# Gated cross-attention and routed feed-forward layer over 32 query blocks

A Trainium2 kernel in raw Bass, and a series of changes to it. Each change is traced through the code, then its result is given.

Every engine walks the same list of named stages for each step k from -3 to 35 and runs only the branches it owns, with blocks at different phases in one step: projections for block k+2, scores for k, exponentials for k-1, feed-forward for the group of block k-4. Many operands are split into high and low F32R parts, and PE sums three products in `exact`. ACT writes the high parts `KHI` and `QHI`, DVE writes `KLO` and `QLO`, Pool converts `CTRAW` into the two-slot `CT`, and DMAs issued mainly by SP copy the parts into the row blocks of `KS` and `QS` that PE reads for the scores. Nothing orders the engines but explicit semaphore waits whose thresholds mostly come from `count`, `group`, `turn` and `group_turn`; a threshold that is not positive is dropped by `held` or `past`.

## The inputs

The reference program's inputs, by name, type and shape:

~~~text
x: float32 [32, 112, 256]
ctx_1024: float32 [32, 375, 256]
g_xattn: float32 [1]
g_ffn: float32 [1]
L0_xattn_wq: float32 [256, 256]
L0_xattn_bq: float32 [256]
L0_xattn_wk: float32 [256, 256]
L0_xattn_bk: float32 [256]
L0_xattn_wv: float32 [256, 256]
L0_xattn_bv: float32 [256]
L0_xattn_wo: float32 [256, 256]
L0_xattn_bo: float32 [256]
L0_ffn_router_w: float32 [256, 8]
L0_ffn_w1: float32 [256, 1024]
L0_ffn_b1: float32 [1024]
L0_ffn_w2: float32 [1024, 256]
L0_ffn_b2: float32 [256]
~~~

## The kernel

This version passes the check below. Parts that the changes do not touch are left out, as marked.

~~~python
from contextlib import ExitStack
import concourse.bass as bass
from concourse import mybir
F32 = mybir.dt.float32
F32R = mybir.dt.float32r
ALU = mybir.AluOpType
ACT = mybir.ActivationFunctionType
AX = mybir.AxisListType
NB, SQ, D = 32, 112, 256
SK = 375
SKP = SK + 1
NH, DH = 16, 16
NPAIR = NH // 2
FF, NE = 1024, 8
GB = 2
NG = NB // GB
TOK = GB * SQ
DC = D // 128
FC = FF // 128
KC, KN = 3, SK // 3
SCALE = float(DH) ** -0.5
EPS = 1e-5
LAG = 4
RING = 4
VW = DH + 1
HR = 3
W2_PART = 2
def stages(text):
    out, head = [], 0
    for word in text.split():
        name, _, i = word.partition(".")
        if name == "s":
            i, head = head, head + 1
        out.append((name, int(i or 0)))
    return out
ORDER = [stages(text) for text in (
    """m km cl xl ct mt s k.0 x2t s k.1 l1 s n1 up.0 s up.1 lo.0 n2 up.2 lo.1 s up.3 lo.2 up.4 lo.3 s up.5
       lo.4 up.6 lo.5 s up.7 lo.6 xn s rt lo.7 st.0 s rx xt st.1 v.0 st.2 s st.3 q.0 st.4 s q.1 st.5 s st.6
       wo st.7 s st.8 s v.1 st.9 s st.10 s st.11 v.2 pv.0 pv.1 pv.2 pv.3 au""",
    """m qm km cl ol ct mt s k.0 n1 s k.1 rw.0 s n2 rw.1 v.0 rw.2 s v.1 s rw.3 wo s st.0 rw.4 s st.1 rw.5
       dh.0 rw.6 st.2 s rw.7 st.3 s dn.0 st.4 s st.5 s dh.1 st.6 s st.7 dn.1 st.8 s st.9 s s st.10 s st.11
       v.2 pv.0 pv.1 pv.2 pv.3 au x2n xb""")]
SPECIAL = {k: stages(text) for k, text in (
    (-2, """l1 wk wq ct.1 cl.1 lw1 xn xt q.0 q.1 wv k.0 k.1 qa tg v.0 v.1 v.2"""),
    (-1, """w1 qm km.1 ct.1 cl.1 v.0 v.1 v.2 k.0 k.1 km"""),
    (0, """l1 ct.1 on.1 cl.1 wl km s s s xn s s xt s s k.0 s s k.1 s q.0 s q.1 s s s s s v.0 v.1 v.2 ct on"""),
    (1, """m cl.1 qm.0 km xl.1 lw2.0 ol mt s k.0 s k.1 qb s n1 s v.0 s v.1 s v.2 s s s st.0 s st.1 s st.2 s st.3
       s st.4 s st.5 s st.6 s st.7 st.8 st.9 st.10 st.11 pv.0 pv.1 pv.2 pv.3 au ct on bo xb.1 xb"""),
    (2, """m cl.1 km lw2.1 cl xl mt s k.0 l1 s k.1 s n1 s n2 s w2.0 s wr s xn s ct on st.0 s xt st.1 v.0 st.2 s
       st.3 q.0 st.4 s q.1 st.5 s st.6 wo st.7 s st.8 s v.1 st.9 s st.10 s st.11 v.2 w2.1 pv.0 pv.1 pv.2
       pv.3 au"""),
    (3, """m lw2.2 qm lw2.3 km cl ol ct mt s k.0 n1 s k.1 s n2 v.0 s v.1 s wo w2.2 s st.0 s st.1 st.2 s st.3 s
       st.4 s st.5 s st.6 s st.7 s st.8 s st.9 s s w2.3 st.10 st.11 v.2 pv.0 pv.1 pv.2 pv.3 au x2n xb"""),
    (4, """m km cl xl ct mt s k.0 s x2t s k.1 l1 s n1 up.0 s up.1 lo.0 n2 up.2 lo.1 s up.3 lo.2 up.4 lo.3 s up.5
       lo.4 up.6 lo.5 s up.7 lo.6 xn s rt lo.7 st.0 s rx xt st.1 v.0 st.2 s st.3 q.0 st.4 s q.1 st.5 s st.6
       wo st.7 s st.8 s v.1 st.9 s st.10 st.11 v.2 pv.0 pv.1 pv.2 pv.3 au"""),
    (-3, """"""),
    (32, """m mt x2t n1 up.0 up.1 lo.0 up.2 lo.1 n2 up.3 lo.2 up.4 lo.3 up.5 lo.4 up.6 lo.5 up.7 lo.6 rt lo.7
       st.0 rx st.1 wo st.2 rw.0 rw.1 st.3 rw.2 rw.3 dh.0 st.4 rw.4 rw.5 st.5 rw.6 st.6 rw.7 st.7 dn.0 st.8
       st.9 st.10 st.11 pv.0 pv.1 pv.2 pv.3 au"""),
    (33, """n1 dh.1 n2 wo x2n dn.1 ol"""),
    (34, """x2t up.0 up.1 lo.0 up.2 lo.1 up.3 lo.2 up.4 lo.3 up.5 lo.4 up.6 lo.5 up.7 lo.6 rt rx lo.7"""),
    (35, """rw.0 rw.1 rw.2 rw.3 rw.4 rw.5 rw.6 rw.7 dh.0 dh.1 dn.0 dn.1 ol"""),
)}
def banks(order):
    users = [x for x in order if x[0] in ("k", "v", "wo", "up", "q", "dh")]
    of = {stage: n % 2 for n, stage in enumerate(users)}
    return of | {("dn", i): p for (op, i), p in of.items() if op == "dh"}
class At:
    def __init__(self, it, k):
        self.it, self.k = it, k
        self.j = k % GB
        self.ring = k % RING
        self.par = k % 2
        self.gpar = (k // GB) % 2
        self.gquad = (k // GB) % 4
        self.order = SPECIAL.get(k, ORDER[self.j])
        self.banks = banks(self.order)
        self.exists = not isinstance(it, int) or 0 <= k < NB
    def shift(self, d):
        return At(self.it, self.k + d)
    def count(self, per, off=0):
        return self.it * (8 * per) + self.k * per + off
    def turn(self, per):
        return (self.k // 2 + 1) * per
    def group_turn(self, per):
        return (self.k // GB // 2 + 1) * per
    def group(self, per=1, off=0):
        return self.it * (8 // GB * per) + (self.k // GB) * per + off
def past(value):
    return not isinstance(value, int) or value > 0
def held(engine, passed, *waits):
    for s, v in waits:
        if past(v):
            engine.wait_ge(s, v)
            engine.sem_inc(passed, 1)
def build(nc, x, ctxT, g_xattn, g_ffn, wq, bq, wk, bk, wv, bv, wo, bo, wr, w1, b1, w2, b2, out):
    with ExitStack() as ctx:
        def sb(name, shape, dt=F32):
            return ctx.enter_context(nc.sbuf_tensor(name, shape, dt))
        def ps(name):
            return ctx.enter_context(nc.psum_tensor(name, [128, 512], F32))
        def sem(name):
            return ctx.enter_context(nc.semaphore(name))
        WQ = [sb("WQ_HI", [128, DC, D], F32R), sb("WQ_LO", [128, DC, D], F32R)]
        WK = [sb("WK_HI", [128, DC, D], F32R), sb("WK_LO", [128, DC, D], F32R)]
        WV = [sb("WV_HI", [128, DC, D], F32R), sb("WV_LO", [128, DC, D], F32R)]
        WO = sb("WO", [128, DC, D])
        WR = sb("WR", [128, DC, NE])
# ... lines 110 to 112 left out
        BQ = sb("BQ", [128, DC])
        BK = sb("BK", [128, DC])
        B1 = sb("B1", [128, FC])
        BV = sb("BV", [KN, D])
        BO = sb("BO", [SQ, D])
        B2 = sb("B2", [SQ, D])
        GATE = sb("GATE", [128, 2])
        TG = sb("TG", [128, 2])
        IDENT = sb("IDENT", [128, 128])
        MHALF = sb("MHALF", [SQ, GB])
        X = sb("X", [SQ, 4, GB, D])
        CTRAW = sb("CTRAW", [128, DC, SK])
        CT = [sb("CT_HI", [128, 2, DC, SKP], F32R), sb("CT_LO", [128, 2, DC, SKP], F32R)]
# ... lines 126 to 129 left out
        XN = sb("XN", [SQ, GB, D])
        XT = [sb("XT_HI", [128, DC, TOK], F32R), sb("XT_LO", [128, DC, TOK], F32R)]
        QHI = sb("QHI", [128, DC, TOK], F32R)
        QLO = sb("QLO", [128, DC, TOK], F32R)
        QS = sb("QS", [128, NH, RING * SQ], F32R)
        KHI = sb("KHI", [128, DC, SK], F32R)
        KLO = sb("KLO", [128, DC, SK], F32R)
        KS = sb("KS", [128, RING, NPAIR, SKP], F32R)
        VA = sb("VA", [KN, RING, KC, NH, VW])
        NEGM = sb("NEGM", [SQ, 2, NH])
        MHI = sb("MHI", [NH, SQ], F32R)
        MLO = sb("MLO", [NH, SQ], F32R)
        PROBS = sb("PROBS", [128, KC * NH * SQ])
        AU = sb("AU", [128, 4 * SQ])
        RINV = sb("RINV", [SQ, 4, 4])
        AN = sb("AN", [SQ, 4, 4, DH])
        ANT = sb("ANT", [128, DC, SQ])
# ... lines 147 to 151 left out
        HG = sb("HG", [128, HR, TOK])
        HT = [sb("HT_HI", [128, FC, TOK], F32R), sb("HT_LO", [128, FC, TOK], F32R)]
        LG = sb("LG", [SQ, GB, NE])
        SORTED = sb("SORTED", [SQ, GB, NE])
        DIFF = sb("DIFF", [SQ, GB, NE])
        ER = sb("ER", [SQ, GB, NE])
        ZR = sb("ZR", [SQ, 4, GB])
        PR = sb("PR", [SQ, GB, 2])
        WN = sb("WN", [SQ, GB, 2])
        WS = sb("WS", [SQ, GB])
        WT = sb("WT", [SQ, GB])
        S_BANK = [ps("S0"), ps("S1")]
        T_BANK = [ps("T0"), ps("T1")]
        P_BANK = [ps("P0"), ps("P1")]
        OT = ps("OT")
        TR = ps("TR")
# ... lines 168 to 186 left out
        ct_hi_done = sem("ct_hi_done")
        ct_lo_done = sem("ct_lo_done")
        pool_zeroed = sem("pool_zeroed")
        dve_zeroed = sem("dve_zeroed")
# ... lines 191 to 203 left out
        q_ready = sem("q_ready")
        qhi_done = sem("qhi_done")
        qlo_done = sem("qlo_done")
        qhi_moved = [sem("qhi_moved0"), sem("qhi_moved1")]
        qlo_moved = [sem("qlo_moved0"), sem("qlo_moved1")]
# ... lines 209 to 259 left out
        KHI_MOVES, KLO_MOVES = 2 * 4 * 16, 4 * 16
        QHI_MOVES, QLO_MOVES = 2 * 2 * 4 * 16, 2 * 4 * 16
        N_PROJ = 1 + 2
        N_REST = 1 + 2 + 2
        TURNED = TR[:, 0:DC * TOK].rearrange("p (c n) -> p c n", c=DC)
        B2W = XN[:, 0, :]
        PT = PROBS[:, :].rearrange("p (k n) -> p k n", k=KC)
        def raw(first, chunks, width):
            return PROBS[:, first:first + chunks * width].rearrange("p (c n) -> p c n", c=chunks)
        W1_IN, WK_IN, WV_IN, WQ_IN = raw(0, DC, FF), raw(DC * FF, DC, D), raw(DC * (FF + D), DC, D), raw(DC * (FF + 2 * D), DC, D)
        W2_IN = HG[:, :, :].rearrange("p r n -> p (r n)")[:, 0:W2_PART * D].rearrange("p (c n) -> p c n", c=W2_PART)
        def w2_part(i):
            return slice(W2_PART * i, min(W2_PART * (i + 1), FC))
        SPLIT = {"wk": (WK_IN, WK, wk_loaded, wk_split), "wq": (WQ_IN, WQ, wq_loaded, wq_split),
                 "wv": (WV_IN, WV, wv_loaded, wv_split), "w1": (W1_IN, W1, w1_loaded, w1_split)}
        block = ctx.enter_context(nc.Block())
        def run(engine, step):
            for k in range(-3, NB + LAG):
                step(At(0, k))
        def move_q(engine, g, row):
            cols = slice(GB * g.gpar * SQ, GB * (g.gpar + 1) * SQ)
            part, moved = (QLO, qlo_moved) if row == 2 else (QHI, qhi_moved)
            for hh in range(2):
                for p in range(4):
                    r0, c0 = 32 * row + DH * hh, 64 * hh + DH * p
                    engine.dma_start(QS[r0:r0 + DH, 2 * p + hh:NH:8, cols].bitcast(F32),
                                     part[c0:c0 + DH, :, :].bitcast(F32)).then_inc(moved[g.gpar], 16)
        def move_k(engine, b, row):
            part, moved = (KLO, klo_moved) if row == 1 else (KHI, khi_moved)
            for p in range(4):
                engine.dma_start(KS[32 * row:32 * row + 32, b.ring, p:NPAIR:4, 0:SK].bitcast(F32),
                                 part[32 * p:32 * p + 32, :, :].bitcast(F32)).then_inc(moved[b.par], 16)
        @block.sync
        def _(sp):
            def load(dst, src, loaded):
                sp.dma_start(dst, src).then_inc(loaded, 16)
# ... lines 296 to 306 left out
            def at(first, n):
                return slice(first, first + n) if isinstance(first, int) else bass.ds(sp.snap(first), n)
            def step(b):
                for op, i in b.order:
                    q = b.shift(-i)
                    nxt, nn, n4 = q.shift(1), q.shift(2), q.shift(4)
                    prv, ng, pg = q.shift(-1), q.shift(GB), q.shift(-LAG)
                    if op == "lw1":
                        load(W1_IN, w1.rearrange("(c p) n -> p c n", p=128), w1_loaded)
                    if op == "lw2":
                        part = w2_part(i)
                        if i:
                            sp.wait_ge(w2_split, 2 * i)
                        load(W2_IN[:, 0:part.stop - part.start, :],
                             w2[part.start * 128:part.stop * 128].rearrange("(c p) n -> p c n", p=128), w2_loaded)
                    if op == "wl":
                        load(B1[:, :], b1, rest_loaded)
                        load(BO[:, :], bo.partition_broadcast(SQ), rest_loaded)
                        load(B2[:, :], b2.partition_broadcast(SQ), rest_loaded)
                        for dst, src in ((WO, wo), (WR, wr)):
                            load(dst[:, :, :], src.rearrange("(c p) n -> p c n", p=128), rest_loaded)
                    if op == "m" and prv.exists:
                        cols = slice(prv.ring * SQ, (prv.ring + 1) * SQ)
                        held(sp, sp_passed, (mhi_done, prv.count(1, 1)))
                        sp.dma_start(QS[96:97, :, cols].bitcast(F32), MHI[:, :].bitcast(F32)).then_inc(m_loaded, 16)
                        held(sp, sp_passed, (mlo_done, prv.count(1, 1)))
                        sp.dma_start(QS[97:98, :, cols].bitcast(F32), MLO[:, :].bitcast(F32)).then_inc(m_loaded, 16)
                    if op == "qm" and nxt.exists:
                        held(sp, sp_passed, (qhi_done, nxt.group(DC, DC)), (st_ready, q.group(12 * GB)))
                        if nxt.k == 0:
                            sp.wait_ge(pool_zeroed, 3)
                            sp.wait_ge(dve_zeroed, 5)
                        move_q(sp, nxt, 0)
                        if nxt.k >= 2 * GB:
                            move_q(sp, nxt, 1)
                            held(sp, sp_passed, (qlo_done, nxt.group(DC, DC)))
                            move_q(sp, nxt, 2)
                    if op == "km" and nn.exists:
                        held(sp, sp_passed, (st_ready, nn.count(12, -36)), (khi_done, nn.count(2, 2)))
                        move_k(sp, nn, 0)
                        move_k(sp, nn, 2)
                        held(sp, sp_passed, (klo_done, nn.count(2, 2)))
                        move_k(sp, nn, 1)
                    if op == "cl" and n4.exists:
                        src = ctxT[n4.k:n4.k + 1].rearrange("o p (c n) -> (o p) c n", c=DC)
                        held(sp, sp_passed, (ct_lo_done, n4.count(1)))
                        sp.dma_start(CTRAW[:, :, :], src).then_inc(ct_loaded, 16)
                    if op == "xl" and q.exists and q.shift(2 * GB).exists:
                        src = x[at(q.group(GB, 2 * GB), GB)].rearrange("j q d -> q j d")
                        held(sp, sp_passed, (x1_done, q.group(GB, -GB)), (xn_done, q.group(GB, GB)))
                        sp.dma_start(X[:, q.shift(2 * GB).gquad, :, :], src).then_inc(x_loaded[q.gpar], 16)
                    if op == "ol" and pg.exists:
                        dst = out[at(pg.group(GB), GB)].rearrange("j q d -> q j d")
                        held(sp, sp_passed, (y_done, pg.group(GB, 2 * GB)))
                        sp.dma_start(dst, X1[:, pg.gpar, :, :]).then_inc(out_stored, 16)
# ... lines 362 to 364 left out
        def _(pool):
# ... lines 366 to 375 left out
            def rstd(mv, ve, res, ve_sem, res_sem, n):
                pool.tensor_scalar(ve[:, :], mv[:, :, 1], EPS, None, ALU.add).then_inc(ve_sem, 1)
                pool.wait_ge(ve_sem, n)
                pool.tensor_tensor(res[:, :], ve[:, :], MHALF[:, :], ALU.pow).then_inc(res_sem, 1)
            def step(b):
                ng, lg, pg = b.shift(GB), b.shift(-GB), b.shift(-LAG)
                for op, i in b.order:
                    if op == "bo":
                        pool.wait_ge(tanh_done, 1)
                        pool.wait_ge(rest_loaded, 16 * N_REST)
                        pool.tensor_scalar(BO[:, :], BO[:, :], TG[0:SQ, 0:1], None, ALU.mult).then_inc(bo_done, 1)
                        pool.wait_ge(bo_done, 1)
                    if op == "ct" and b.shift(3 - i).exists:
                        n3 = b.shift(3 - i)
                        held(pool, pool_passed, (v_ready, n3.shift(-2).count(3, 3)), (ct_loaded, n3.count(16, 16)))
                        pool.tensor_copy(CT[0][:, n3.par, :, 0:SK], CTRAW[:, :, :]).then_inc(ct_hi_done, 1)
                        pool.wait_ge(ct_hi_done, n3.count(1, 1))
                        pool.tensor_tensor(CT[1][:, n3.par, :, 0:SK], CTRAW[:, :, :],
                                           CT[0][:, n3.par, :, 0:SK].bitcast(F32), ALU.subtract).then_inc(ct_lo_done, 1)
                        converted[0] = n3.k + 1
                    if op == "on":
                        slot = b.k + 1 - i
                        pool.wait_ge(ct_lo_done, converted[0])
                        pool.memset(KS[96:98, slot, :, :].bitcast(F32), 1.0).then_inc(ones_done, 1)
                        pool.wait_ge(ones_done, slot + 1)
                    if op == "lo" and pg.exists:
# ... lines 402 to 406 left out
                        pool.tensor_tensor(HT[1][:, i, :], HG[:, i % HR, :], HT[0][:, i, :].bitcast(F32),
                                           ALU.subtract).then_inc(htlo_done, 1)
                    if op == "l1" and ng.exists:
                        held(pool, pool_passed, (mv1_done, ng.group(GB, GB)))
                        rstd(MV1[:, :], VE1, RSTD1, ve1_done, rstd1_done, ng.group(1, 1))
# ... lines 412 to 414 left out
                    if op == "rw" and i == 7 and pg.exists:
                        for t in range(GB):
# ... lines 417 to 419 left out
                            pool.tensor_tensor(X1[:, pg.gpar, t, :], X1[:, pg.gpar, t, :], B2W,
                                               ALU.add).then_inc(x1b_done, 1)
                    if op == "xb" and b.shift(1 - 2 * i).exists:
                        nxt = b.shift(1 - 2 * i)
                        held(pool, pool_passed, (xn_done, nxt.group(GB, GB)))
                        pool.tensor_tensor(X[:, nxt.gquad, :, :], X[:, nxt.gquad, :, :],
                                           BO[:, :].unsqueeze(1).to_broadcast([SQ, GB, D]), ALU.add).then_inc(xb_done, 1)
            run(pool, step)
        @block.scalar
        def _(act):
            def step(b):
                nn, prv, pp2 = b.shift(2), b.shift(-1), b.shift(-2)
                ng, pg = b.shift(GB), b.shift(-LAG)
                if b.k == 3:
                    act.wait_ge(rest_loaded, 16 * N_REST)
                for stage in b.order:
                    op, i = stage
                    bank = P_BANK[b.banks.get(stage, 0)]
                    if op in SPLIT:
                        raw_in, parts, loaded, split = SPLIT[op]
                        act.wait_ge(loaded, 16)
                        act.activation(parts[0][:, :, :], raw_in, ACT.Copy).then_inc(split, 1)
                    if op == "w2":
                        part = w2_part(i)
                        act.wait_ge(w2_loaded, 16 * (i + 1))
                        act.activation(W2[0][:, part, :], W2_IN[:, 0:part.stop - part.start, :],
                                       ACT.Copy).then_inc(w2_split, 1)
                    if op in ("qa", "qb"):
                        group = ng if op == "qa" else b.shift(1)
                        act.wait_ge(pool_zeroed, 3)
                        act.wait_ge(dve_zeroed, 5)
                        act.wait_ge(qhi_done, group.group(DC, DC))
                        move_q(act, group, 1)
                        act.wait_ge(qlo_done, group.group(DC, DC))
                        move_q(act, group, 2)
                    if op == "tg":
                        act.wait_ge(proj_loaded, 16 * N_PROJ)
                        act.activation(TG[:, :], GATE[:, :], ACT.Tanh).then_inc(tanh_done, 1)
                    if op == "mt" and prv.exists:
                        act.wait_ge(mt_ready, prv.count(1, 1))
                        if past(prv.count(32)):
                            act.wait_ge(m_loaded, prv.count(32))
                        act.activation(MHI[:, :], TR[0:NH, 0:SQ], ACT.Copy).then_inc(mhi_done, 1)
                    if op == "k" and nn.exists:
                        if nn.k == 0:
                            act.wait_ge(bias_loaded, 32)
                        act.wait_ge(k_ready, nn.count(2, i + 1))
                        if nn.k > 0:
                            last = nn.shift(-1)
                            act.wait_ge(khi_moved[last.par], last.turn(KHI_MOVES))
                        act.activation(KHI[:, i, :], bank[:, 0:SK], ACT.Identity,
                                       bias=BK[:, i:i + 1]).then_inc(khi_done, 1)
                    if op == "xt" and ng.exists:
                        act.wait_ge(xt_ready, ng.group(1, 1))
                        if pg.exists:
                            act.wait_ge(lg_ready, pg.group(1, 1))
                        act.activation(XT[0][:, :, :], TURNED, ACT.Copy).then_inc(xthi_done, 1)
                    if op == "q" and ng.exists:
# ... lines 478 to 480 left out
                        if ng.k > 0:
                            last = ng.shift(-GB)
                            act.wait_ge(qhi_moved[last.gpar], last.group_turn(QHI_MOVES))
                        act.activation(QHI[:, i, :], bank[:, 0:TOK], ACT.Identity,
                                       bias=BQ[:, i:i + 1]).then_inc(qhi_done, 1)
                    if op == "st" and prv.exists:
                        pp, k = i // KC, i % KC
                        if prv.k == 0 and i == 0:
# ... lines 489 to 493 left out
                        act.activation(PT[0:KN, k, pp * 4 * SQ:(pp + 1) * 4 * SQ], T_BANK[i % 2][0:KN, 0:4 * SQ],
                                       ACT.Exp, scale=SCALE).then_inc(exp_done, 1)
                    if op == "au" and prv.exists:
                        act.wait_ge(pv_done, prv.count(4, 4))
                        if past(prv.count(1)):
                            act.wait_ge(ot_turned, prv.count(1))
                        act.activation(AU[:, :], OT[:, 0:4 * SQ], ACT.Copy).then_inc(au_done, 1)
                    if op == "n2" and pp2.exists:
                        act.wait_ge(an_turned, pp2.count(1, 1))
                        if past(pp2.count(1)):
# ... lines 504 to 522 left out
        def _(dve):
# ... lines 524 to 533 left out
            def step(b):
                nn, prv, pp2 = b.shift(2), b.shift(-1), b.shift(-2)
                ng, lg, pg = b.shift(GB), b.shift(-GB), b.shift(-LAG)
                for stage in b.order:
                    op, i = stage
                    bank = P_BANK[b.banks.get(stage, 0)]
                    if op in SPLIT:
                        raw_in, parts, _, split = SPLIT[op]
                        dve.wait_ge(split, 1)
                        dve.tensor_tensor(parts[1][:, :, :], raw_in, parts[0][:, :, :].bitcast(F32),
                                          ALU.subtract).then_inc(split, 1)
                    if op == "w2":
                        part = w2_part(i)
                        dve.wait_ge(w2_split, 2 * i + 1)
                        dve.tensor_tensor(W2[1][:, part, :], W2_IN[:, 0:part.stop - part.start, :],
                                          W2[0][:, part, :].bitcast(F32), ALU.subtract).then_inc(w2_split, 1)
                    if op == "tg":
                        dve.wait_ge(tanh_done, 1)
                    if op == "wr":
                        dve.wait_ge(rest_loaded, 16 * N_REST)
                        dve.tensor_copy(WR2[:, :, 0, :], WR[:, :, :]).then_inc(wr_split, 1)
                        dve.wait_ge(wr_split, 1)
                        dve.tensor_tensor(WR2[:, :, 1, :], WR[:, :, :], WR2[:, :, 0, :].bitcast(F32),
                                          ALU.subtract).then_inc(wr_split, 1)
                    if op == "mt" and prv.exists:
                        dve.wait_ge(mhi_done, prv.count(1, 1))
                        if past(prv.count(32)):
# ... lines 561 to 569 left out
                    if op == "k" and nn.exists:
# ... lines 571 to 573 left out
                        if nn.k > 0:
                            last = nn.shift(-1)
                            dve.wait_ge(klo_moved[last.par], last.turn(KLO_MOVES))
                        dve.scalar_tensor_tensor(out=KLO[:, i, :], in0=bank[:, 0:SK], scalar=BK[:, i:i + 1],
                                                 in1=KHI[:, i, :].bitcast(F32), op0=ALU.add,
                                                 op1=ALU.subtract).then_inc(klo_done, 1)
                    if op == "q" and ng.exists:
                        if ng.k == 0:
                            dve.wait_ge(bias_loaded, 32)
                        dve.wait_ge(qhi_done, ng.group(DC, i + 1))
                        if ng.k > 0:
                            last = ng.shift(-GB)
                            dve.wait_ge(qlo_moved[last.gpar], last.group_turn(QLO_MOVES))
                        dve.scalar_tensor_tensor(out=QLO[:, i, :], in0=bank[:, 0:TOK],
                                                 scalar=BQ[:, i:i + 1], in1=QHI[:, i, :].bitcast(F32),
                                                 op0=ALU.add, op1=ALU.subtract).then_inc(qlo_done, 1)
                    if op == "v" and nn.exists:
                        dve.wait_ge(v_ready, nn.count(3, i + 1))
                        if i == 0 and past(nn.count(4, -12)):
                            dve.wait_ge(pv_done, nn.count(4, -12))
                        dve.tensor_tensor(VA[:, nn.ring, i, :, 0:DH],
                                          bank[0:KN, 0:D].rearrange("p (h d) -> p h d", h=NH),
                                          BV[:, :].rearrange("p (h d) -> p h d", h=NH), ALU.add).then_inc(v_done, 1)
                    if op == "n1" and pp2.exists:
                        turned = TR[0:SQ, 0:512].rearrange("p (s j e) -> p s j e", s=4, j=4)
                        dve.wait_ge(ot_turned, pp2.count(1, 1))
# ... lines 600 to 606 left out
                    if op == "wo" and pp2.exists:
# ... lines 608 to 620 left out
                        dve.bn_aggr(MV2[:, pp2.gpar, pp2.j, :], BST2[:, pp2.j, :]).then_inc(mv2_done, 1)
                    if op == "l1" and ng.exists:
                        dve.wait_ge(x_loaded[ng.gpar], ng.it * (8 // GB // 2 * 16) + ng.k // GB // 2 * 16 + 16)
                        for t in range(GB):
                            dve.bn_stats(BST1[:, t, :], X[:, ng.gquad, t, :]).then_inc(stats1_done, 1)
                        for t in range(GB):
                            held(dve, dve_passed, (stats1_done, ng.group(GB, t + 1)))
                            dve.bn_aggr(MV1[:, t, :], BST1[:, t, :]).then_inc(mv1_done, 1)
                    if op == "xn" and ng.exists:
                        dve.wait_ge(rstd1_done, ng.group(1, 1))
                        for t in range(GB):
                            dve.tensor_scalar(XN[:, t, :], X[:, ng.gquad, t, :], MV1[:, t, 0:1], RSTD1[:, t:t + 1],
                                              ALU.subtract, ALU.mult).then_inc(xn_done, 1)
                    if op in ("xt", "x2t"):
                        g, ready, done = (ng, xthi_done, xtlo_done) if op == "xt" else (pg, x2thi_done, x2tlo_done)
                        if g.exists:
                            dve.wait_ge(ready, g.group(1, 1))
# ... lines 638 to 696 left out
        def _(pe):
# ... lines 698 to 700 left out
            def take(bank, read_sem, value):
                for s, n in last[bank]:
                    pe.wait_ge(s, n)
                last[bank] = [(read_sem, value)]
            def exact(out, lhs, rhs, chunks=range(DC), first=0, last=DC - 1):
                for c in chunks:
                    for n, (a, w) in enumerate(((0, 0), (0, 1), (1, 0))):
                        mm = pe.matmul(out, lhs(a, c), rhs(w, c), start=(c == first and n == 0),
                                       stop=(c == last and n == 2))
                return mm
            def step(b):
                nn, prv, pp2 = b.shift(2), b.shift(-1), b.shift(-2)
                ng, pg = b.shift(GB), b.shift(-LAG)
                for stage in b.order:
                    op, i = stage
                    p = b.banks.get(stage, 0)
                    if op == "mt" and prv.exists:
                        take("TR", mlo_done, prv.count(1, 1))
                        pe.wait_ge(max_done, prv.count(16, 16))
                        pe.transpose(TR[0:NH, 0:SQ], NEGM[:, prv.par, :], IDENT[0:SQ, 0:SQ]).then_inc(mt_ready, 1)
                    if op == "s" and b.exists:
# ... lines 722 to 731 left out
                        pe.matmul(S_BANK[i % 2][0:SQ, 0:SKP], QS[0:96, i, b.ring * SQ:(b.ring + 1) * SQ],
                                  KS[0:96, b.ring, i // 2, :], start=True, stop=True).then_inc(s_ready, 1)
                    if op == "st" and prv.exists:
                        pp, k = i // KC, i % KC
                        if i == 0:
# ... lines 737 to 747 left out
                        mm.then_inc(st_ready, 1)
                    if op == "pv" and prv.exists:
                        if i == 0:
                            if past(prv.count(1)):
# ... lines 752 to 760 left out
                        mm.then_inc(pv_done, 1)
                    if op == "n1" and pp2.exists:
                        take("TR", an_done, pp2.count(1, 1))
                        pe.wait_ge(au_done, pp2.count(1, 1))
# ... lines 765 to 767 left out
                        mm.then_inc(ot_turned, 1)
                    if op == "n2" and pp2.exists:
                        take("TR", ant_done, pp2.count(1, 1))
                        pe.wait_ge(an_done, pp2.count(1, 1))
# ... lines 772 to 774 left out
                                              IDENT[0:SQ, 0:SQ])
                        mm.then_inc(an_turned, 1)
                    if op == "wo" and pp2.exists:
                        take(p, x1_done, pp2.count(1, 1))
                        pe.wait_ge(ant_done, pp2.count(1, 1))
                        if pp2.k == 0:
                            pe.wait_ge(rest_loaded, 16 * N_REST)
                        for c in range(DC):
                            mm = pe.matmul(P_BANK[p][0:SQ, 0:D], ANT[:, c, :], WO[:, c, :],
                                           start=(c == 0), stop=(c == DC - 1))
                        mm.then_inc(wo_ready, 1)
                    if op == "k" and nn.exists:
                        take(p, klo_done, nn.count(2, i + 1))
                        if nn.k == 0:
                            pe.wait_ge(wk_split, 2)
                        if i == 0:
                            pe.wait_ge(ct_lo_done, nn.count(1, 1))
                        exact(P_BANK[p][:, 0:SKP], lambda part, c: WK[part][:, c, i * 128:(i + 1) * 128],
                              lambda part, c: CT[part][:, nn.par, c, :]).then_inc(k_ready, 1)
                    if op == "v" and nn.exists:
                        take(p, v_done, nn.count(3, i + 1))
                        if i == 0:
                            pe.wait_ge(ct_lo_done, nn.count(1, 1))
                        if nn.k == 0:
                            pe.wait_ge(wv_split, 2)
                        exact(P_BANK[p][0:KN, 0:D], lambda part, c: CT[part][:, nn.par, c, i * KN:(i + 1) * KN],
                              lambda part, c: WV[part][:, c, :]).then_inc(v_ready, 1)
                    if op == "xt" and ng.exists:
                        take("TR", xtlo_done, ng.group(1, 1))
                        pe.wait_ge(xn_done, ng.group(GB, GB))
                        for c in range(DC):
                            for t in range(GB):
                                mm = pe.transpose(TR[:, c * TOK + t * SQ:c * TOK + (t + 1) * SQ],
                                                  XN[:, t, c * 128:(c + 1) * 128], IDENT[0:SQ, 0:SQ])
                        mm.then_inc(xt_ready, 1)
                    if op == "q" and ng.exists:
                        take(p, qlo_done, ng.group(DC, i + 1))
                        if b.k == -GB:
                            pe.wait_ge(wq_split, 2)
                        pe.wait_ge(xtlo_done, ng.group(1, 1))
                        exact(P_BANK[p][:, 0:TOK], lambda part, c: WQ[part][:, c, i * 128:(i + 1) * 128],
                              lambda part, c: XT[part][:, c, :]).then_inc(q_ready, 1)
                    if op == "x2t" and pg.exists:
                        take("TR", x2tlo_done, pg.group(1, 1))
# ... lines 819 to 842 left out
                    if op in ("dh", "dn") and pg.exists:
                        if op == "dh":
# ... lines 845 to 847 left out
                            pe.wait_ge(htlo_done, pg.group(FC, FC // 2))
                        else:
                            pe.wait_ge(htlo_done, pg.group(FC, FC))
                        mm = exact(P_BANK[p][0:SQ, 0:D], lambda part, c: HT[part][:, c, i * SQ:(i + 1) * SQ],
                                   lambda part, c: W2[part][:, c, :],
                                   range(0, FC // 2) if op == "dh" else range(FC // 2, FC), last=FC - 1)
                        if op == "dn":
                            mm.then_inc(dn_ready, 1)
            run(pe, step)
def kernel(**inputs):
# ... lines 858 to 860 left out
    def columns(v):
        return np.ascontiguousarray(np.reshape(v, (-1, 128)).T)
    def heads_apart(w):
        return np.ascontiguousarray(w.reshape(-1, DC, 4, 2, DH).transpose(0, 1, 3, 2, 4).reshape(w.shape))
    given = {n: np.asarray(v) for n, v in inputs.items()}
    laid = {
# ... lines 867 to 877 left out
        "wo": given["L0_xattn_wo"],
        "bo": given["L0_xattn_bo"],
        "wr": given["L0_ffn_router_w"],
        "w1": given["L0_ffn_w1"],
        "b1": columns(given["L0_ffn_b1"]),
        "w2": given["L0_ffn_w2"],
        "b2": given["L0_ffn_b2"],
    }
    nc = bacc.Bacc("TRN2", target_bir_lowering=False, num_devices=1, dynamic_dma_scratch_size=1024)
    aps = {n: nc.dram_tensor(f"in_{n}", v.shape, mybir.dt.from_np(v.dtype), kind="ExternalInput").ap()
           for n, v in laid.items()}
    out = nc.dram_tensor("out_y", (NB, SQ, D), F32, kind="ExternalOutput").ap()
# ... lines 890 to 893 left out
~~~

## The check

Each version is built for the chip and then run in the instruction-level simulator with its race detector on. The run must end, and the outputs must be finite and agree with the reference within bounds. A version can fail by a data race (a PSUM bank conflict among them), a semaphore race, a deadlock, NaN or inf, wrong values, a read of memory that it has not written, or a refusal by the build. The simulator fills memory that was never written with NaN and refuses most reads of bytes that still belong to an earlier tile.

## Change 1, to the kernel above

This one passes the check and is taken as given; some later changes start from it.

~~~diff
--- before.py
+++ after.py
@@ -43,10 +43,10 @@
 SPECIAL = {k: stages(text) for k, text in (
     (-2, """l1 wk wq ct.1 cl.1 lw1 xn xt q.0 q.1 wv k.0 k.1 qa tg v.0 v.1 v.2"""),
     (-1, """w1 qm km.1 ct.1 cl.1 v.0 v.1 v.2 k.0 k.1 km"""),
-    (0, """l1 ct.1 on.1 cl.1 wl km s s s xn s s xt s s k.0 s s k.1 s q.0 s q.1 s s s s s v.0 v.1 v.2 ct on"""),
-    (1, """m cl.1 qm.0 km xl.1 lw2.0 ol mt s k.0 s k.1 qb s n1 s v.0 s v.1 s v.2 s s s st.0 s st.1 s st.2 s st.3
-       s st.4 s st.5 s st.6 s st.7 st.8 st.9 st.10 st.11 pv.0 pv.1 pv.2 pv.3 au ct on bo xb.1 xb"""),
-    (2, """m cl.1 km lw2.1 cl xl mt s k.0 l1 s k.1 s n1 s n2 s w2.0 s wr s xn s ct on st.0 s xt st.1 v.0 st.2 s
+    (0, """l1 ct.1 on.1 cl.1 wl s s s xn s s xt s s s q.0 s s q.1 qm.-1 s s qa s k.0 s k.1 s s v.0 v.1 v.2 ct on"""),
+    (1, """xl.1 m km.1 cl.1 lw2.0 km ol mt s k.0 n1 s k.1 s v.0 s v.1 s v.2 s st.0 s st.1 s st.2 s st.3 s st.4 s
+       st.5 s st.6 s st.7 s st.8 s st.9 s st.10 st.11 pv.0 pv.1 pv.2 pv.3 au ct on bo xb.1 xb"""),
+    (2, """m cl.1 w2.0 km lw2.1 cl xl mt s k.0 l1 s k.1 s n1 s n2 s s wr s xn s ct on st.0 s xt st.1 v.0 st.2 s
        st.3 q.0 st.4 s q.1 st.5 s st.6 wo st.7 s st.8 s v.1 st.9 s st.10 s st.11 v.2 w2.1 pv.0 pv.1 pv.2
        pv.3 au"""),
     (3, """m lw2.2 qm lw2.3 km cl ol ct mt s k.0 n1 s k.1 s n2 v.0 s v.1 s wo w2.2 s st.0 s st.1 st.2 s st.3 s
@@ -444,14 +444,13 @@
                         act.wait_ge(w2_loaded, 16 * (i + 1))
                         act.activation(W2[0][:, part, :], W2_IN[:, 0:part.stop - part.start, :],
                                        ACT.Copy).then_inc(w2_split, 1)
-                    if op in ("qa", "qb"):
-                        group = ng if op == "qa" else b.shift(1)
+                    if op == "qa":
                         act.wait_ge(pool_zeroed, 3)
                         act.wait_ge(dve_zeroed, 5)
-                        act.wait_ge(qhi_done, group.group(DC, DC))
-                        move_q(act, group, 1)
-                        act.wait_ge(qlo_done, group.group(DC, DC))
-                        move_q(act, group, 2)
+                        act.wait_ge(qhi_done, ng.group(DC, DC))
+                        move_q(act, ng, 1)
+                        act.wait_ge(qlo_done, ng.group(DC, DC))
+                        move_q(act, ng, 2)
                     if op == "tg":
                         act.wait_ge(proj_loaded, 16 * N_PROJ)
                         act.activation(TG[:, :], GATE[:, :], ACT.Tanh).then_inc(tanh_done, 1)
~~~

## Change 2, on top of change 1

~~~diff
--- before.py
+++ after.py
@@ -43,8 +43,8 @@
 SPECIAL = {k: stages(text) for k, text in (
     (-2, """l1 wk wq ct.1 cl.1 lw1 xn xt q.0 q.1 wv k.0 k.1 qa tg v.0 v.1 v.2"""),
     (-1, """w1 qm km.1 ct.1 cl.1 v.0 v.1 v.2 k.0 k.1 km"""),
-    (0, """l1 ct.1 on.1 cl.1 wl s s s xn s s xt s s s q.0 s s q.1 qm.-1 s s qa s k.0 s k.1 s s v.0 v.1 v.2 ct on"""),
-    (1, """xl.1 m km.1 cl.1 lw2.0 km ol mt s k.0 n1 s k.1 s v.0 s v.1 s v.2 s st.0 s st.1 s st.2 s st.3 s st.4 s
+    (0, """l1 ct.1 on.1 cl.1 wl s s s xn s s xt s s s q.0 s s q.1 s s s k.0 s k.1 s s v.0 v.1 v.2 km ct on"""),
+    (1, """xl.1 m cl.1 lw2.0 qm km ol mt s k.0 n1 s k.1 s v.0 s v.1 s v.2 s st.0 s st.1 s st.2 s st.3 s st.4 s
        st.5 s st.6 s st.7 s st.8 s st.9 s st.10 st.11 pv.0 pv.1 pv.2 pv.3 au ct on bo xb.1 xb"""),
     (2, """m cl.1 w2.0 km lw2.1 cl xl mt s k.0 l1 s k.1 s n1 s n2 s s wr s xn s ct on st.0 s xt st.1 v.0 st.2 s
        st.3 q.0 st.4 s q.1 st.5 s st.6 wo st.7 s st.8 s v.1 st.9 s st.10 s st.11 v.2 w2.1 pv.0 pv.1 pv.2
@@ -337,7 +337,7 @@
                             sp.wait_ge(pool_zeroed, 3)
                             sp.wait_ge(dve_zeroed, 5)
                         move_q(sp, nxt, 0)
-                        if nxt.k >= 2 * GB:
+                        if nxt.k:
                             move_q(sp, nxt, 1)
                             held(sp, sp_passed, (qlo_done, nxt.group(DC, DC)))
                             move_q(sp, nxt, 2)
@@ -447,9 +447,9 @@
                     if op == "qa":
                         act.wait_ge(pool_zeroed, 3)
                         act.wait_ge(dve_zeroed, 5)
-                        act.wait_ge(qhi_done, ng.group(DC, DC))
+                        act.wait_ge(qhi_done, DC)
                         move_q(act, ng, 1)
-                        act.wait_ge(qlo_done, ng.group(DC, DC))
+                        act.wait_ge(qlo_done, DC)
                         move_q(act, ng, 2)
                     if op == "tg":
                         act.wait_ge(proj_loaded, 16 * N_PROJ)
@@ -792,8 +792,6 @@
                               lambda part, c: CT[part][:, nn.par, c, :]).then_inc(k_ready, 1)
                     if op == "v" and nn.exists:
                         take(p, v_done, nn.count(3, i + 1))
-                        if i == 0:
-                            pe.wait_ge(ct_lo_done, nn.count(1, 1))
                         if nn.k == 0:
                             pe.wait_ge(wv_split, 2)
                         exact(P_BANK[p][0:KN, 0:D], lambda part, c: CT[part][:, nn.par, c, i * KN:(i + 1) * KN],
~~~

This change has SP move every query row of the second group in step 1, returns block 2's `km` to step 0, uses constant `qa` waits, and removes the `ct_lo_done` wait from PE's `v`. Two things are to be checked: whether `qhi_moved` and `qlo_moved` reach their expected totals for each group, and whether every `v` matmul reads `CT` only after its block's conversion has finished.

Group 0 keeps ACT's rows 1 and 2 from `qa` in step -2 and SP's row 0 from `qm` in step -1. For group 1, `qm` in step 1 has `nxt.k` = 2, so `if nxt.k:` adds rows 1 and 2 to row 0. A row is 8 DMAs of 16, so each group adds 256 to its `qhi_moved` and 128 to its `qlo_moved`, equal to `QHI_MOVES` and `QLO_MOVES`. The constant `DC` = 2 equals `ng.group(DC, DC)` for group 0, the only group with a `qa`. This place holds.

With the `v` wait gone, PE's only `ct_lo_done` wait in the printed lines is in `k` at i == 0. Step -1 lists `v.0 v.1 v.2 k.0 k.1`, so block 1's `v.0` comes first, when PE has waited only for `ct_lo_done` 1, block 0's conversion.

Block 1 uses `CT` slot 1, which Pool fills at `ct.1` of step -1 after `ct_loaded` 32. Before `v.0` PE does nothing else in that step but `take(0, ...)`, a wait for `v_done` 3 left by block 0's `v.2`; DVE's count says nothing of Pool's conversion into that slot. The first matmul reads `CT_HI` slot 1 unordered with Pool's `tensor_copy` into it.

Verdict: it fails with a data race.

Result: the version failed with a data race.

~~~text
RaceCondition: Single-core race (core 0)
READ(CT_HI) without proper synchronization with prior op WRITE(CT_HI) which is Pool instruction #15, but this READ is only synchronized with Pool instructions through #14.
Prior Instruction I-1528 :  PL TensorCopy out=[dt.float32r@CT_HI_set+752:[[1504, 128], [376, 2], [1, 375]]] in=[dt.float32@CTRAW_set:[[750, 128], [1, 750]]]  update:S[ct_hi_done]++1
Current Instruction I-8003 :  PE Matmult wait:S[v_done]>=3 out=[dt.float32@P0_set:[[512, 125], [1, 256]]] in=[dt.float32r@WV_HI_set:[[512, 128], [1, 256]], dt.float32r@CT_HI_set+752:[[1504, 128], [1, 125]]] start_tensor_calc=True stop_tensor_calc=False tile_size=(128, 128) tile_position=(0, 0) 
~~~

## Change 3, on top of change 1

~~~diff
--- before.py
+++ after.py
@@ -43,8 +43,8 @@
 SPECIAL = {k: stages(text) for k, text in (
     (-2, """l1 wk wq ct.1 cl.1 lw1 xn xt q.0 q.1 wv k.0 k.1 qa tg v.0 v.1 v.2"""),
     (-1, """w1 qm km.1 ct.1 cl.1 v.0 v.1 v.2 k.0 k.1 km"""),
-    (0, """l1 ct.1 on.1 cl.1 wl s s s xn s s xt s s s q.0 s s q.1 qm.-1 s s qa s k.0 s k.1 s s v.0 v.1 v.2 ct on"""),
-    (1, """xl.1 m km.1 cl.1 lw2.0 km ol mt s k.0 n1 s k.1 s v.0 s v.1 s v.2 s st.0 s st.1 s st.2 s st.3 s st.4 s
+    (0, """l1 ct.1 on.1 cl.1 wl s s s xn s s xt s s s q.0 s s q.1 s s s k.0 s k.1 s s v.0 v.1 v.2 km ct on"""),
+    (1, """xl.1 m cl.1 lw2.0 qm km ol mt s k.0 n1 s k.1 s v.0 s v.1 s v.2 s st.0 s st.1 s st.2 s st.3 s st.4 s
        st.5 s st.6 s st.7 s st.8 s st.9 s st.10 st.11 pv.0 pv.1 pv.2 pv.3 au ct on bo xb.1 xb"""),
     (2, """m cl.1 w2.0 km lw2.1 cl xl mt s k.0 l1 s k.1 s n1 s n2 s s wr s xn s ct on st.0 s xt st.1 v.0 st.2 s
        st.3 q.0 st.4 s q.1 st.5 s st.6 wo st.7 s st.8 s v.1 st.9 s st.10 s st.11 v.2 w2.1 pv.0 pv.1 pv.2
@@ -337,7 +337,7 @@
                             sp.wait_ge(pool_zeroed, 3)
                             sp.wait_ge(dve_zeroed, 5)
                         move_q(sp, nxt, 0)
-                        if nxt.k >= 2 * GB:
+                        if nxt.k:
                             move_q(sp, nxt, 1)
                             held(sp, sp_passed, (qlo_done, nxt.group(DC, DC)))
                             move_q(sp, nxt, 2)
@@ -447,9 +447,9 @@
                     if op == "qa":
                         act.wait_ge(pool_zeroed, 3)
                         act.wait_ge(dve_zeroed, 5)
-                        act.wait_ge(qhi_done, ng.group(DC, DC))
+                        act.wait_ge(qhi_done, DC)
                         move_q(act, ng, 1)
-                        act.wait_ge(qlo_done, ng.group(DC, DC))
+                        act.wait_ge(qlo_done, DC)
                         move_q(act, ng, 2)
                     if op == "tg":
                         act.wait_ge(proj_loaded, 16 * N_PROJ)
~~~

This change gives SP all query-row moves of the second group in step 1, returns block 2's `km` to step 0, and makes the `qa` waits the constant `DC`. Two things are to be checked: whether `DC` on `qhi_done` and `qlo_done` covers the group at every remaining `qa`, and whether SP's added `qlo_done` wait in `qm` can be met without work queued behind it.

Only the list for step -2 still contains `qa`. There `ng` is block 0, and `ng.group(DC, DC)` is 0 * 2 + 2 = 2, exactly `DC`. `qhi_done` reaches 2 through ACT's `q.0` and `q.1` and `qlo_done` reaches 2 through DVE's, both earlier in that list, so rows 1 and 2 of group 0 read finished `QHI` and `QLO`. SP's `if nxt.k:` is false for `nxt.k` = 0, so no row is moved twice.

In step 1 `nxt.k` = 2, and SP moves rows 0 and 1 after `qhi_done` 4 and row 2 after `qlo_done` 4. DVE makes counts 3 and 4 at `q.0` and `q.1` of step 0, needing `qhi_done` 3 and 4 and `qlo_moved[0]` 128, which `qa` supplied with 8 DMAs of 16. ACT's `q` there needs `qhi_moved[0]` 256: row 1 from step -2 and row 0 from step -1.

Behind `qm` on SP stands `km` for block 3, which waits for `khi_done` 8. Step 1's `k.0` needs `khi_moved[0]` 256, already issued by `km` in step 0. Nothing queued behind the `qlo_done` wait feeds it.

Verdict: it passes the check.

Result: the version passed the check.

## Change 4, to the kernel above

~~~diff
--- before.py
+++ after.py
@@ -43,10 +43,10 @@
 SPECIAL = {k: stages(text) for k, text in (
     (-2, """l1 wk wq ct.1 cl.1 lw1 xn xt q.0 q.1 wv k.0 k.1 qa tg v.0 v.1 v.2"""),
     (-1, """w1 qm km.1 ct.1 cl.1 v.0 v.1 v.2 k.0 k.1 km"""),
-    (0, """l1 ct.1 on.1 cl.1 wl km s s s xn s s xt s s k.0 s s k.1 s q.0 s q.1 s s s s s v.0 v.1 v.2 ct on"""),
-    (1, """m cl.1 qm.0 km xl.1 lw2.0 ol mt s k.0 s k.1 qb s n1 s v.0 s v.1 s v.2 s s s st.0 s st.1 s st.2 s st.3
-       s st.4 s st.5 s st.6 s st.7 st.8 st.9 st.10 st.11 pv.0 pv.1 pv.2 pv.3 au ct on bo xb.1 xb"""),
-    (2, """m cl.1 km lw2.1 cl xl mt s k.0 l1 s k.1 s n1 s n2 s w2.0 s wr s xn s ct on st.0 s xt st.1 v.0 st.2 s
+    (0, """l1 ct.1 on.1 cl.1 wl s s s xn s s xt s s s q.0 s s q.1 s s s k.0 s k.1 s s v.0 v.1 v.2 km ct on"""),
+    (1, """xl.1 m cl.1 lw2.0 qm km ol mt s k.0 n1 s k.1 s v.0 s v.1 s v.2 s st.0 s st.1 s st.2 s st.3 s st.4 s
+       st.5 s st.6 s st.7 s st.8 s st.9 s st.10 st.11 pv.0 pv.1 pv.2 pv.3 au ct on bo xb.1 xb"""),
+    (2, """m cl.1 w2.0 km lw2.1 cl xl mt s k.0 l1 s k.1 s n1 s n2 s s wr s xn s ct on st.0 s xt st.1 v.0 st.2 s
        st.3 q.0 st.4 s q.1 st.5 s st.6 wo st.7 s st.8 s v.1 st.9 s st.10 s st.11 v.2 w2.1 pv.0 pv.1 pv.2
        pv.3 au"""),
     (3, """m lw2.2 qm lw2.3 km cl ol ct mt s k.0 n1 s k.1 s n2 v.0 s v.1 s wo w2.2 s st.0 s st.1 st.2 s st.3 s
@@ -337,7 +337,7 @@
                             sp.wait_ge(pool_zeroed, 3)
                             sp.wait_ge(dve_zeroed, 5)
                         move_q(sp, nxt, 0)
-                        if nxt.k >= 2 * GB:
+                        if nxt.k:
                             move_q(sp, nxt, 1)
                             held(sp, sp_passed, (qlo_done, nxt.group(DC, DC)))
                             move_q(sp, nxt, 2)
~~~

This change reorders steps 0 to 2, takes `qb` out of the schedule while leaving its code, and lets SP move all query rows for every group after the first. Two things are to be checked: whether each group's `QS` rows are moved exactly once without `qb`, and whether `km` and `qm` in their new positions let ACT's `khi_moved` waits in `k` be satisfied.

No list names `qb`, so that arm of the ACT branch never runs, and `qa` stands only in step -2. Group 0 gets rows 1 and 2 there and row 0 from SP in step -1, where `nxt.k` = 0 makes `if nxt.k:` false. Group 1 has one `qm`, in step 1 with `nxt.k` = 2, and SP moves rows 0, 1 and 2 after `qhi_done` 4 and `qlo_done` 4. Later `qm` stages have `nxt.k` of 4 or more and moved all three rows under the old test too. Every group therefore adds 256 to `qhi_moved` and 128 to `qlo_moved`, once.

SP owns only `cl.1`, `wl` and `km` in step 0, in the same order as previously. That `km` waits for `khi_done` and `klo_done` 6 and lifts `khi_moved[0]` to 256, which ACT's `k.0` for block 3 needs in step 1. Step 0's own `k.0` needs `khi_moved[1]` 128, issued in step -1.

In step 1 `m` asks for `mt`, which precedes `k.0`; `cl.1` asks for `ct_lo_done` 4 and `qm` for step 0's `q`. `km` then lifts `khi_moved[1]` to 256 for step 2's `k.0`.

Verdict: it passes the check.

Result: the version passed the check.

## Change 5, on top of change 4

~~~diff
--- before.py
+++ after.py
@@ -43,8 +43,8 @@
 SPECIAL = {k: stages(text) for k, text in (
     (-2, """l1 wk wq ct.1 cl.1 lw1 xn xt q.0 q.1 wv k.0 k.1 qa tg v.0 v.1 v.2"""),
     (-1, """w1 qm km.1 ct.1 cl.1 v.0 v.1 v.2 k.0 k.1 km"""),
-    (0, """l1 ct.1 on.1 cl.1 wl s s s xn s s xt s s s q.0 s s q.1 s s s k.0 s k.1 s s v.0 v.1 v.2 km ct on"""),
-    (1, """xl.1 m cl.1 lw2.0 qm km ol mt s k.0 n1 s k.1 s v.0 s v.1 s v.2 s st.0 s st.1 s st.2 s st.3 s st.4 s
+    (0, """l1 ct.1 on.1 cl.1 wl s s s xn s s xt s s s q.0 s s q.1 qm.-1 s s qa s k.0 s k.1 s s v.0 v.1 v.2 ct on"""),
+    (1, """xl.1 m km.1 cl.1 lw2.0 km ol mt s k.0 n1 s k.1 s v.0 s v.1 s v.2 s st.0 s st.1 s st.2 s st.3 s st.4 s
        st.5 s st.6 s st.7 s st.8 s st.9 s st.10 st.11 pv.0 pv.1 pv.2 pv.3 au ct on bo xb.1 xb"""),
     (2, """m cl.1 w2.0 km lw2.1 cl xl mt s k.0 l1 s k.1 s n1 s n2 s s wr s xn s ct on st.0 s xt st.1 v.0 st.2 s
        st.3 q.0 st.4 s q.1 st.5 s st.6 wo st.7 s st.8 s v.1 st.9 s st.10 s st.11 v.2 w2.1 pv.0 pv.1 pv.2
@@ -337,7 +337,7 @@
                             sp.wait_ge(pool_zeroed, 3)
                             sp.wait_ge(dve_zeroed, 5)
                         move_q(sp, nxt, 0)
-                        if nxt.k:
+                        if nxt.k >= 2 * GB:
                             move_q(sp, nxt, 1)
                             held(sp, sp_passed, (qlo_done, nxt.group(DC, DC)))
                             move_q(sp, nxt, 2)
~~~

This change schedules `qm.-1` and `qa` in step 0 for the second group, moves block 2's `km` into step 1, and restores the `2 * GB` threshold in SP's `qm`. Two things are to be checked: whether `km.1` moves `KHI` and `KLO` before block 3's `k` overwrites them without a circular wait, and whether `qa` and `qm.-1` select the same group and together fill its `QS` rows.

`KHI` and `KLO` are single buffers. Block 3's `k.0` in step 1 makes ACT wait for `khi_moved[0]` at `last.turn(KHI_MOVES)` = 2 * 128 = 256 and DVE for `klo_moved[0]` at 2 * 64 = 128. Block 0 gave half of each. `km.1` has `nn` = 2 and adds the other half: two `KHI` rows of 4 * 16 and one `KLO` row. It waits for `khi_done` and `klo_done` 6, from `k.0` and `k.1` of step 0. In step 1 only `xl.1` and `m` stand before it on SP; `xl.1` needs `xn_done` 2, and `m` needs `mt`, which precedes `k.0` and whose `m_loaded` threshold is 0. The later `km` for block 3 waits for `khi_done` 8, after these moves are issued. No circle closes.

In step 0 `qa` takes `group` = `ng` = 2, and `qm.-1` takes q = 1, `nxt` = 2: both are group 1. With `nxt.k >= 2 * GB` false at 2, SP moves row 0 and ACT moves rows 1 and 2. Their waits are `qhi_done` 4 and `qlo_done` 4, made by `q.0` and `q.1` earlier in the list. That gives 256 on `qhi_moved[1]` and 128 on `qlo_moved[1]`, with all three rows filled once.

Verdict: it passes the check.

Result: the version passed the check.
